# A change to a kernel

A Trainium2 kernel in raw Bass. Each change is traced through the code before it is run; then its result is given, and at the end why.

## The inputs

The reference program's inputs, by name, type and shape:

~~~text
x: float32 [1250, 768]
src: int32 [41250]
dst: int32 [41250]
L0_gnn_W1: float32 [1024, 768]
L0_gnn_att_src1: float32 [8, 128]
L0_gnn_att_dst1: float32 [8, 128]
L0_gnn_b1: float32 [1024]
L0_gnn_W2: float32 [768, 1024]
L0_gnn_att_src2: float32 [1, 768]
L0_gnn_att_dst2: float32 [1, 768]
L0_gnn_b2: float32 [768]
L0_ffn_phi: float32 [4, 1024, 768]
L0_ffn_w1: float32 [4, 768, 384]
L0_ffn_b1: float32 [4, 384]
L0_ffn_w2: float32 [4, 384, 768]
L0_ffn_b2: float32 [4, 768]
~~~

## The kernel

This version passes the check below. Parts that the changes do not touch are left out, as marked.

~~~python
import itertools
import math
import numpy as np
import concourse.bass as bass
from concourse import mybir
F32 = mybir.dt.float32
F16 = mybir.dt.float16
I32 = mybir.dt.int32
ALU = mybir.AluOpType
ACT = mybir.ActivationFunctionType
AX_X = mybir.AxisListType.X
ds = bass.ds
P = 128
N = 1250
NT = -(-N // P)
NP = NT * P
# ... lines 17 to 20 left out
D = 768
KD = D // P
HEADS = 8
C1 = HEADS * P
KC = C1 // P
EXPERTS = 4
SLOTS = 1024
HID = 384
KH = HID // P
ST = EXPERTS * SLOTS // P
STE = SLOTS // P
HALF = N // 2
BANK = 512
# ... lines 34 to 42 left out
STRIP = 32
STRIPS = P // STRIP
NO_NODE = 4095
MASK = 1e30
NONE = 2.0 ** -25
NONE_TIMES = MASK / 17.0
# ... lines 49 to 54 stand in the diff
    ((0, 0, 0, 3),), ((0, 0, 3, 2),), ((0, 0, 5, 3),), ((0, 0, 8, 2),), ((1, 0, 0, 3),), ((1, 0, 3, 4),),
)
S_NORM = 256.0
S_WEIGHT = 1024.0
S_ACT = 32.0
S_PROB = 4096.0
S_COMB = 1.0
S_TURN = 64.0
def at_least(eng, sem, value):
    if not isinstance(value, int) or value > 0:
        eng.wait_ge(sem, value)
def split_product(eng, out, lhs, rhs, first, last):
    (lh, ll), (rh, rl) = lhs, rhs
    eng.matmul(out, lh, rh, start=first, stop=False, skip_group_check=True)
    eng.matmul(out, lh, rl, start=False, stop=False, skip_group_check=True)
    return eng.matmul(out, ll, rh, start=False, stop=last, skip_group_check=True)
# ... lines 71 to 82 left out
        self.end, self.n = nc.sbuf_usable_end, 0
# ... lines 84 to 90 left out
def build(nc, x, edges, w1t, att1, gb1, w2t, att2, gb2, phi, fw1, fb1, fw2, fb2, out):
    mem = Memory(nc)
    taken = []
    def sem(name):
        taken.append(nc.alloc_semaphore(name=name))
        return taken[-1]
# ... lines 97 to 101 left out
    const = constants(nc, mem, sem)
    scratch = {
        "a1": nc.dram_tensor("a1_rows", [HEADS * NT, P], F32).ap(),
        "inv": nc.dram_tensor("inv_rows", [HEADS * len(DST_CHUNKS), BANK], F32).ap(),
        "a2": nc.dram_tensor("a2_rows", [2, NP], F32).ap(),
        "row_max": nc.dram_tensor("row_max_rows", [NT, P], F32).ap(),
        "logits": nc.dram_tensor("logits_t", [ST, P, N], F32).ap(),
        "x1": nc.dram_tensor("x1", [NP, D], F32).ap(),
# ... lines 110 to 114 left out
    mem.at = after_xw - NT * NP * 4
    ln_c = mem("ln_c", [P, NT, NP], F32)
    assert mem.at == after_xw
    mem.at = after_xw - NT * NP * 4
# ... lines 119 to 122 left out
    mem.at = after_xw + 2 * NP * 2
# ... lines 124 to 130 left out
    mem.at = temps
    in_s, in_bias = sem("in_s"), sem("in_bias")
    first_stage(nc, mem, early, sem, const, x, edges, w1t, att1, w2t, att2, gb1, h, nad1, scratch["a1"], s_row1,
                in_s, bias_col, in_bias, v2, ln_c)
    assert early.at <= after_xw
    mem.at = temps
    attend_heads(nc, mem, sem, const, ln_c, h, h1, nad1, s_row1, in_s, bias_col, in_bias, scratch["a1"],
                 scratch["inv"])
    new_part()
    mem.at = after_xw
# ... lines 141 to 144 left out
    mem.at = after_h1
    z = [mem(f"z_{q}", [P, NT, D], F16) for q in ("hi", "lo")]
    in_phi = [sem(f"in_phi{i}") for i in range(2)]
    ph_hi, ph_lo = sem("ph_hi"), sem("ph_lo")
    phf, ph, after_phi = second_layer(nc, mem, sem, const, ln_c, pt, h1t, z, v2, x2t, xw, w2t, fw1, gb2, x,
                                      scratch["a2"], scratch["x1"], phi, in_phi, ph_hi, ph_lo)
# ... lines 151 to 157 stand in the diff
    mem.at = base
# ... lines 159 to 165 stand in the diff
    mem.at = after_top
# ... lines 167 to 173 stand in the diff
    assert mem.at <= end_running
# ... lines 175 to 187 stand in the diff
    picks = mem("picks", [P, EXPERTS, EXPERTS], F32)
    one = mem("one", [P, 1], F32)
    ones = mem("ones", [P, P], F32)
    eps = mem("eps", [P, 1], F32)
    none = mem("none", [P, 1], F32)
    iota = mem("iota", [P, NP], F16)
    zeros = mem("zeros", [P, BANK], F16)
    filled, made = sem("const_filled"), sem("const_made")
    with nc.Block() as block:
        @block.gpsimd
        def _(eng):
            eng.memset(ident[:, :], 0.0).then_inc(filled, 1)
            eng.memset(picks[:, :, :], 0.0).then_inc(filled, 1)
            eng.memset(one[:, :], 1.0).then_inc(made, 1)
            eng.memset(ones[:, :], 1.0).then_inc(made, 1)
            eng.memset(eps[:, :], 1e-5).then_inc(made, 1)
            eng.memset(none[:, :], NONE).then_inc(made, 1)
            eng.memset(zeros[:, :], 0.0).then_inc(made, 1)
            eng.iota(iota[:, :], [[1, NP]], base=0, channel_multiplier=0,
                     allow_small_or_imprecise_dtypes=True).then_inc(made, 1)
            eng.wait_ge(filled, 2)
            eng.affine_select(out=ident[:, :], in_=ident[:, :], compare_op=ALU.not_equal, fill=1.0,
                              base=0, pattern=[[-1, P]], channel_multiplier=1).then_inc(made, 1)
            eng.affine_select(out=picks[:, :, :], in_=picks[:, :, :], compare_op=ALU.not_equal,
                              fill=1.0, base=0, pattern=[[1, EXPERTS], [-1, EXPERTS]],
                              channel_multiplier=0).then_inc(made, 1)
            eng.wait_ge(made, 8)
    return {"ident": ident, "picks": picks, "one": one, "ones": ones, "eps": eps, "none": none, "iota": iota, "zeros": zeros}
def first_stage(nc, mem, early, sem, const, rows, edges, w1t, att1, w2t, att2, bias, h, nad, a_rows, s_row, in_s,
                bias_col, in_bias, v2, ln_c):
    XS, XT, RING, PIECE = 4, 3, 3, 6
# ... lines 219 to 221 left out
    MOST = NT * -(-ET // GROUP)
    assert len(ON_DVE) == PIECES and PIECES % RING == 0
    early_at = early.at
    xs = early("xs", [P, XS, D], F32)
# ... lines 226 to 235 left out
    wt = [mem(f"wt_{q}", [P, KD, C1], F16) for q in ("hi", "lo")]
    after_wt = mem.at
    mem.at = wt_at
# ... lines 239 to 242 left out
    mem.at = after_wt - PIECE * HALF_PADDED * 2 // 32 * 32
# ... lines 244 to 246 left out
    mem.at = after_rows
    number = mem("number", [P, 3, N], F32)
    after_one = mem.at
    mem.at = after_wt
# ... lines 251 to 253 left out
    mem.at = after_one
# ... lines 255 to 258 left out
    dev, inv, rstd = (mem(n, [P, NT], F32) for n in ("dev", "inv", "rstd"))
# ... lines 260 to 273 left out
    mem.at = at_tiles
    minus_dst = mem("minus_dst", [P, ETP], F32)
    assert mem.at <= after_tiles
    mem.at = after_tiles
    tiles = mem("tiles", [P, NT], F16)
    ends = mem("ends", [P, 2 * NT], F32)
    top = mem("top", [2 * NT, 1], F32)
# ... lines 281 to 292 left out
    wt_hi, wt_lo = sem("fs_wt_hi"), sem("fs_wt_lo")
# ... lines 294 to 297 left out
    in_edges, iotas, pads, casts, prep = (
        sem("fs_in_edges"), sem("fs_iotas"), sem("fs_pads"), sem("fs_casts"), sem("fs_prep"))
# ... lines 300 to 376 left out
        def _(eng):
            eng.memset(level[:, :], LEVEL[0]).then_inc(levels, 1)
            eng.memset(minus_level[:, :], -LEVEL[1]).then_inc(levels, 1)
            eng.iota(up[:, :], [[1, ET]], base=1, channel_multiplier=0,
                     allow_small_or_imprecise_dtypes=True).then_inc(iotas, 1)
            eng.iota(down[:, :], [[-1, ET]], base=ET, channel_multiplier=0,
                     allow_small_or_imprecise_dtypes=True).then_inc(iotas, 1)
            eng.iota(tiles[:, :], [[1, NT]], base=0, channel_multiplier=0,
                     allow_small_or_imprecise_dtypes=True).then_inc(iotas, 1)
            eng.wait_ge(iotas, 3)
            eng.wait_ge(levels, 2)
            eng.wait_ge(casts, 7)
            for tile in range(3):
                eng.memset(number[:, tile, :], 0.0).then_inc(cleared, 1)
            eng.wait_ge(cleared, 3)
            eng.memset(number[:, 0, 0:1], 0.0).then_inc(number_ready, 2)
# ... lines 393 to 531 left out
            def finish(j):
                eng.wait_ge(ln_ready, j + 1)
                eng.scalar_tensor_tensor(ln_c[:, j, 0:N], lns[:, j % 2, :], NONE_TIMES, lns[:, j % 2, :],
                                         ALU.mult, ALU.min).then_inc(out_ready, 1)
# ... lines 536 to 689 left out
            def product(t):
                eng.wait_ge(x_lo, t + 1)
                if t >= 2:
                    eng.wait_ge(weighted_ready, t - 1)
                    eng.wait_ge(h_read, t - 1)
                for k in range(KD):
                    if t == 0:
                        eng.wait_ge(wt_lo, k + 1)
                    for c in range(2):
                        cols = slice(c * BANK, (c + 1) * BANK)
                        mm = split_product(eng, h_out(t)[:, cols], [q[:, t % XT, k, :] for q in xt],
                                           [q[:, k, cols] for q in wt], k == 0, k == KD - 1)
                mm.then_inc(h_done, 1)
# ... lines 703 to 755 left out
    STEPS = HEADS * NT
    RING = 3
# ... lines 758 to 760 left out
    top, neg_top, den, scaled, factor = (
        mem(n, [P, STEPS], F32) for n in ("top", "neg_top", "den", "scaled", "factor"))
    inv = mem("inv", [P, 2, BANK], F32)
# ... lines 764 to 767 left out
    pads, bias_ready = sem("at_pads"), sem("at_bias")
    relu_ready, base_ready, q_ready = sem("at_relu"), sem("at_base"), sem("at_q")
    neg_ready, p_ready, p_turned = sem("at_neg"), sem("at_p"), sem("at_pt")
# ... lines 771 to 824 left out
        def _(eng):
            eng.memset(q[:, :, N:NP], 0.0).then_inc(pads, 1)
            for k in range(STEPS):
                head, j = divmod(k, NT)
                eng.wait_ge(in_s, 16 * (head + 1))
                if k >= 2:
                    eng.wait_ge(q_ready, k - 1)
                eng.tensor_tensor(base[:, k % 2, 0:N], s_row[:, head % 2, 0:N], ln_c[:, j, 0:N], ALU.add)\
                   .then_inc(base_ready, 1)
# ... lines 834 to 929 left out
                        eng.tensor_scalar(spread[:, i * P:(i + 1) * P], const["ident"][:, :],
                                          factor[:, head * NT + a + i:head * NT + a + i + 1], None, ALU.mult)\
# ... lines 932 to 969 left out
def second_layer(nc, mem, sem, const, ln_c, pt, h1t, z, v2, x2t, xw, w2t, fw1, bias, x_in, a_rows, x_out, phi,
                 in_phi, ph_hi, ph_lo):
    RING = 4
# ... lines 973 to 979 left out
    mem.at = staged_at
    ew1f = mem("ew1f", [P, 2, W], F32)
    assert mem.at <= after_staged
    mem.at = after_staged
# ... lines 984 to 988 left out
    mem.at = after_soft - 2 * NP * 4
# ... lines 990 to 992 left out
    mem.at = after_staged
# ... lines 994 to 996 left out
    mem.at = after_soft
# ... lines 998 to 1000 left out
    dcol, nad, top, neg_top, den, scaled, factor = (
        mem(n, [P, NT], F32) for n in ("dcol", "nad", "top", "neg_top", "den", "scaled", "factor"))
# ... lines 1003 to 1006 left out
    in_w2 = [sem(f"sl_in_w2_{i}") for i in range(RING)]
# ... lines 1008 to 1010 left out
    nad_ready, relu_ready, base_ready, q_ready, neg_ready, p_ready = (
        sem("sl_nad"), sem("sl_relu"), sem("sl_base"), sem("sl_q"), sem("sl_neg"), sem("sl_p"))
# ... lines 1013 to 1025 left out
    with nc.psum_tensor("sl_a", [P, 3, BANK], F32) as turned3, \
            nc.psum_tensor("sl_b", [P, 5, BANK], F32) as five, nc.Block() as block:
        turned = turned3[:, :, :].rearrange("p b n -> p (b n)")
# ... lines 1029 to 1072 left out
        def _(eng):
            eng.memset(base[0:2, 1, N:NP], 0.0).then_inc(padded, 1)
            for j in range(NT):
                eng.wait_ge(in_s, 16)
                if j >= 2:
                    eng.wait_ge(q_ready, j - 1)
                eng.tensor_tensor(base[:, j % 2, :], s_row[:, :], ln_c[:, j, :], ALU.add)\
                   .then_inc(base_ready, 1)
# ... lines 1081 to 1266 left out
        def _(eng):
# ... lines 1268 to 1308 left out
            def turn_x2(j):
# ... lines 1310 to 1312 left out
                for k in range(KD):
                    mm = eng.transpose(x2_out[:, k * P:(k + 1) * P], normed[:, k * P:(k + 1) * P],
                                       const["ident"][:, :])
                mm.then_inc(x2_turned, 1)
            def inputs(j):
# ... lines 1318 to 1320 left out
                for k in range(KD):
                    if j == 0:
                        eng.wait_ge(ew1_lo, k + 1)
                    for c in range(W // BANK):
                        cols = slice(c * BANK, (c + 1) * BANK)
                        mm = split_product(eng, xw_out(j)[:, cols], [h[:, k, j * P:(j + 1) * P] for h in x2t],
# ... lines 1327 to 1338 left out
def dispatch(nc, mem, sem, const, x2t, xw, phi, fb1, running_max, hid, logits, slots_top, max_rows,
# ... lines 1340 to 1346 left out
    mem.at = after_phi
    neg = mem("neg", [P, 2], F32)
    den = mem("den", [P, 4], F32)
    inv = mem("inv", [P, 2], F32)
    g, g1, g2, th = (mem(n, [P, HID], F32) for n in ("g", "g1", "g2", "th"))
    kept = [sem(f"di_kept{i}") for i in range(2)]
    in_bias, zeroed, max_set, max_ready = (
        sem("di_in_bias"), sem("di_zeroed"), sem("di_max_set"), sem("di_max"))
# ... lines 1355 to 1360 stand in the diff
        sem("di_pt_hi"), sem("di_pt_lo"), sem("di_h"), sem("di_inv"), sem("di_gelu"), sem("di_th"))
    twice, hid_hi, hid_lo = sem("di_twice"), sem("di_hid_hi"), sem("di_hid_lo")
    max_turned, max_col, max_turned2, max_row, row_kept, in_top = (
# ... lines 1364 to 1366 left out
    top = mem("top", [P, 2], F32)
    with (
        nc.psum_tensor("di_l", [P, 3 * BANK], F32) as lp,
        nc.psum_tensor("di_t", [P, 3 * BANK], F32) as tp,
        nc.psum_tensor("di_h", [P, 2, BANK], F32) as hp,
        nc.Block() as block,
    ):
# ... lines 1374 to 1384 left out
        def _(eng):
            eng.dma_start(bias[:, :], fb1.to_broadcast([P, EXPERTS * HID])).then_inc(in_bias, 16)
            def step(s, u):
                w = (u + 1) % 2
                if s == -1:
                    eng.dma_start(phf[:, 1, :, :], phi[1, :, :, :]).then_inc(in_phi[1], 16)
                elif valid(s + 2):
                    eng.wait_ge(ph_lo, s + 1)
                    eng.dma_start(phf[:, u, :, :], phi[ds(s + 2, 1), :, :, :]).then_inc(in_phi[u], 16)
                if valid(s):
                    eng.wait_ge(lg_ready, s + 1)
                    eng.dma_start(logits[ds(s, 1), :, :], lg[:, u, :]).then_inc(kept[u], 16)
                if here(s):
                    at_least(eng, h_done, s)
                    for half, made in enumerate((pn_hi, pn_lo)):
                        eng.wait_ge(made, s + 1)
                        eng.dma_start_transpose(pt[half][:, :, :], pn[half][:, :]).then_inc(in_pt[half], 16)
            for s in range(-1, ST):
                step(s, s % 2)
            eng.wait_ge(l_done, ST)
# ... lines 1405 to 1411 stand in the diff
            eng.wait_ge(row_kept, 16)
            eng.dma_start(slots_top[:, :].rearrange("p (t n) -> p t n", t=NT),
                          max_rows.unsqueeze(0).to_broadcast([P, NT, P])).then_inc(in_top, 16)
            for u in range(2):
# ... lines 1416 to 1427 stand in the diff
                w = (u + 1) % 2
                if logits_end(s):
                    eng.wait_ge(turned_ready, 1)
                    eng.wait_ge(h_done, ST - 1)
                    eng.activation(pt[0][:, :, :].rearrange("p t n -> p (t n)"), tp[:, 0:NP],
                                   ACT.Copy, scale=S_PROB).then_inc(pt_hi, 1)
# ... lines 1434 to 1438 left out
                if logits_end(s):
                    eng.wait_ge(max_turned2, 1)
                    eng.activation(top_row[:, :], lp[0:NT, NP:NP + P], ACT.Copy, bias=-math.log(S_PROB))\
                       .then_inc(max_row, 1)
                if here(s - 2):
                    eng.wait_ge(gel, 4 * (s - 1))
                    at_least(eng, hid_hi, s - 2)
                    eng.activation(th[:, :], g2[:, :], ACT.Tanh, scale=0.7978845608028654)\
# ... lines 1447 to 1453 stand in the diff
                    at_least(eng, max_ready, s - 1)
                    at_least(eng, top_ready, s - 1)
                    at_least(eng, p_ready, s - 1)
                    at_least(eng, kept[u], 16 * ((s - u) // 2))
                    eng.activation(lg[:, u, :], lp[:, 0:N], ACT.Copy, scale=1.0 / (S_NORM * S_WEIGHT))\
                       .then_inc(lg_ready, 1)
                if valid(s):
# ... lines 1461 to 1464 left out
                    eng.activation(p[:, 0:N], lg[:, u, :], ACT.Exp, bias=neg[:, u:u + 1],
                                   accum_out=den[:, u:u + 1]).then_inc(p_ready, 1)
                if here(s):
                    eng.wait_ge(p_ready, s + 1)
                    at_least(eng, in_pt[0], 16 * s)
                    eng.activation(pn[0][:, 0:N], p[:, 0:N], ACT.Copy, scale=S_PROB).then_inc(pn_hi, 1)
            run(eng, step)
        @block.vector
        def _(eng):
            eng.wait_ge(in_bias, 16)
            eng.wait_ge(max_set, 1)
            def step(s, u):
# ... lines 1477 to 1492 left out
                if valid(s - 2):
                    k = s - 2
                    expert = k // STE
# ... lines 1496 to 1500 left out
                if here(s - 2):
                    eng.wait_ge(gel, 4 * k + 1)
                    eng.tensor_tensor(g1[:, :], g[:, :], g[:, :], ALU.mult).then_inc(gel, 1)
# ... lines 1504 to 1507 left out
                    eng.tensor_tensor(g2[:, :], g1[:, :], g[:, :], ALU.mult).then_inc(gel, 1)
                if here(s - 2):
                    k = s - 2
                    eng.wait_ge(th_ready, k + 1)
                    eng.scalar_tensor_tensor(g1[:, :], th[:, :], 1.0, g[:, :], ALU.add, ALU.mult)\
# ... lines 1513 to 1519 stand in the diff
                    at_least(eng, neg_ready, s - 1)
                    eng.tensor_reduce(top[:, u:u + 1], lg[:, u, :], AX_X, ALU.max).then_inc(top_ready, 1)
                    eng.wait_ge(top_ready, s + 1)
                    at_least(eng, p_ready, s - 1)
                    eng.tensor_scalar(neg[:, u:u + 1], top[:, u:u + 1], -1.0, None, ALU.mult)\
# ... lines 1525 to 1528 left out
                if valid(s):
                    eng.wait_ge(p_ready, s + 1)
                    at_least(eng, gel, 4 * (s - 1))
                    eng.reciprocal(inv[:, u:u + 1], den[:, u:u + 1]).then_inc(inv_ready, 1)
                    eng.wait_ge(inv_ready, 2 * s + 1)
                    eng.tensor_scalar(inv[:, u:u + 1], inv[:, u:u + 1], 1.0 / (S_PROB * S_ACT), None,
                                      ALU.mult).then_inc(inv_ready, 1)
# ... lines 1536 to 1545 left out
        def _(eng):
            eng.wait_ge(zeroed, 3)
            def step(s, u):
                w = (u + 1) % 2
                if valid(s):
                    eng.wait_ge(ph_lo, s + 1)
                    at_least(eng, lg_ready, s)
                    for k in range(KD):
                        for a, n in CHUNKS:
                            mm = split_product(eng, lp[:, a:a + n], [q[:, u, k, :] for q in ph],
# ... lines 1556 to 1558 left out
                if logits_end(s):
                    eng.wait_ge(p_ready, ST)
                    for t in range(NT):
                        mm = eng.transpose(tp[:, t * P:(t + 1) * P], p[:, t * P:(t + 1) * P],
                                           const["ident"][:, :])
                    mm.then_inc(turned_ready, 1)
                if logits_end(s):
                    eng.wait_ge(max_ready, ST)
                    eng.wait_ge(lg_ready, ST)
                    for t in range(NT):
                        mm = eng.transpose(lp[:, t * P:(t + 1) * P], running_max[:, t * P:(t + 1) * P],
                                           const["ident"][:, :])
                    mm.then_inc(max_turned, 1)
                if valid(s - 1):
                    expert = (s - 1) // STE
                    if logits_end(s):
                        eng.wait_ge(pt_lo, 1)
                    else:
                        for arrived in in_pt:
                            eng.wait_ge(arrived, 16 * s)
                    at_least(eng, gel, 4 * (s - 3) + 1)
                    for t in range(NT):
                        if logits_end(s) and t == NT // 2:
                            eng.wait_ge(max_col, 1)
                            eng.transpose(lp[0:NT, NP:NP + P], top_col[:, :], const["ident"][:, :])\
                               .then_inc(max_turned2, 1)
                        mm = split_product(eng, hp[:, w, 0:HID], [q[:, t, :] for q in pt],
                                           [q[:, t, ds(expert * HID, HID)] for q in xw],
                                           t == 0, t == NT - 1)
                    mm.then_inc(h_done, 1)
# ... lines 1589 to 1724 stand in the diff
                eng.tensor_tensor(g1[:, :], g[:, :], g[:, :], ALU.mult).then_inc(gel, 1)
                eng.wait_ge(gel, 4 * k + 2)
                eng.tensor_scalar(g1[:, :], g1[:, :], 0.044715, 1.0, ALU.mult, ALU.add).then_inc(gel, 1)
                eng.wait_ge(gel, 4 * k + 3)
                eng.tensor_tensor(g2[:, :], g1[:, :], g[:, :], ALU.mult).then_inc(gel, 1)
            def last_twice():
                eng.wait_ge(th_ready, ST)
# ... lines 1732 to 1808 stand in the diff
            return yp[:, u, :].rearrange("p (c n) -> p c n", c=2)[:, :, 0:G]
        def pairs(x, u):
            return x[:, u, :].rearrange("p (c n) -> p c n", c=2)
        def store(eng, t):
            rows = min(P, N - t * P)
            eng.wait_ge(y_ready, t + 1)
# ... lines 1815 to 1847 stand in the diff
        def _(eng):
            for k in range(K):
                eng.wait_ge(wt_hi, k + 1)
# ... lines 1851 to 1878 stand in the diff
                    for c in range(2):
                        split_product(eng, yp[:, u, c * BANK:c * BANK + G],
                                      [q[:, k, ds(t * P, P)] for q in comb],
                                      [q[:, k, c * G:(c + 1) * G] for q in wt], k == 0, False)
# ... lines 1883 to 1894 stand in the diff
    import concourse.bacc as bacc
    from concourse.bass_utils import run_bass_kernel_spmd
    given = {k.removeprefix("L0_"): np.asarray(v) for k, v in inputs.items()}
    x = np.zeros((NP, D), np.float32)
    x[:N] = given["x"]
# ... lines 1900 to 1922 left out
~~~

## The check

Each version is built for the chip and then run in the instruction-level simulator with its race detector on. The run must end, and the outputs must be finite and agree with the reference within bounds. A version can fail by a data race, a semaphore race, a deadlock, NaN or inf, wrong values, a read of memory that it has not written, or a refusal by the build. The simulator fills memory that was never written with NaN and refuses most reads of bytes that still belong to an earlier tile.

## Change 1, to the kernel above

~~~diff
--- before.py
+++ after.py
@@ -49,6 +49,7 @@
 TINY = 1e-16
 THIRD = 418
 EARLY_LOADS = 2
+FIRST_HALF = 640
 DST_CHUNKS = ((0, 4), (4, 3), (7, 3))
 PRODUCTS = (
     ((1, 1, 7, 3),), ((2, 1, 0, 3),), ((2, 1, 3, 4),), ((2, 1, 7, 3),),
@@ -151,7 +152,7 @@
     mem.at = temps
     running_max = mem("running_max", [P, NP], F32)
     end_running = mem.at
-    hid = [mem(f"hid_{q}", [P, ST, HID], F16) for q in ("hi", "lo")]
+    hid = [mem("hid_hi", [P, ST, HID + 2], F16), mem("hid_lo", [P, ST, HID], F16)]
     end_hid = mem.at
     slots_top = mem("slots_top", [P, NP], F32)
     after_top = mem.at
@@ -159,7 +160,7 @@
     comb = [mem(f"comb_{q}", [P, EXPERTS * KH, NP], F16) for q in ("hi", "lo")]
     end_comb = mem.at
     assert end_comb == after_xw
-    logits_in = mem("logits_in", [P, STE // 2, 2, HALF], F32)
+    logits_in = mem("logits_in", [P, STE // 2, 2, FIRST_HALF], F32)
     after_logits = mem.at
     assert after_logits <= temps
     in_logits = [sem(f"co_in{i}") for i in range(STE // 2)]
@@ -167,7 +168,8 @@
     last = dispatch(nc, mem, sem, const, x2t, xw, phi, fb1, running_max, hid, scratch["logits"], slots_top,
                     scratch["row_max"], phf, ph, after_phi, in_phi, ph_hi, ph_lo, logits_in, in_logits)
     mem.at = after_top
-    slot_sums = mem("slot_sums", [EXPERTS * STRIPS, NP], F32)
+    sums = mem("sums", [P, NT, EXPERTS], F32)
+    rows = [mem(f"rows_{q}", [P, NT // 2, HID], F16) for q in ("hi", "lo")]
     after_sums = mem.at
     mem.at = after_logits
     wf2 = [mem(f"wf2_{k}", [P, D], F32) for k in range((end_running - mem.at) // (D * 4))]
@@ -175,13 +177,14 @@
     mem.at = after_sums
     in_w2 = sem("in_expert_w2")
     late_at = (nc.sbuf_usable_end - (EXPERTS * KH - len(wf2)) * D * 4) // 64 * 64
-    wf2, sums_dram, sums_kept, pads = combine(nc, mem, sem, slots_top, hid, comb, slot_sums, logits_in, scratch["logits"], wf2, late_at, fw2,
-                  in_w2, in_logits, last)
+    wf2, sum_read, in_comb = combine(nc, mem, sem, slots_top, hid, comb, sums, rows, logits_in, scratch["logits"], wf2,
+                                     late_at, fw2, in_w2, in_logits, last)
     mem.at = end_running
     wt2 = [mem(f"wt2_{q}", [P, EXPERTS * KH, D], F16) for q in ("hi", "lo")]
     assert mem.at <= end_hid
     mem.at = after_sums
-    expert_outputs(nc, mem, sem, comb, slot_sums, sums_dram, sums_kept, pads, wf2, wt2, in_w2, fb2, scratch["x1"], out)
+    expert_outputs(nc, mem, sem, comb, sums, sum_read, in_comb, wf2, wt2, in_w2, fb2, scratch["x1"], out,
+                   const["ident"])
     assert mem.at <= late_at
 def constants(nc, mem, sem):
     ident = mem("ident", [P, P], F32)
@@ -1355,6 +1358,7 @@
     l_done, lg_ready = sem("di_l"), sem("di_lg")
     top_ready, neg_ready, p_ready, turned_ready = (
         sem("di_top"), sem("di_neg"), sem("di_p"), sem("di_turned"))
+    ones_set = sem("di_ones_set")
     pn_hi, pn_lo = sem("di_pn_hi"), sem("di_pn_lo")
     in_pt = [sem(f"di_in_pt_{q}") for q in ("hi", "lo")]
     pt_hi, pt_lo, h_done, inv_ready, gel, th_ready = (
@@ -1405,7 +1409,7 @@
             for u in range(2):
                 eng.wait_ge(kept[u], 16 * (EARLY_LOADS * 2 // 2))
             for i in range(EARLY_LOADS):
-                eng.dma_start(logits_in[:, i, :, :], logits[2 * i:2 * i + 2, :, 0:HALF]
+                eng.dma_start(logits_in[:, i, :, :], logits[2 * i:2 * i + 2, :, 0:FIRST_HALF]
                               .rearrange("s p n -> p s n")).then_inc(in_logits[i], 16)
             eng.wait_ge(max_row, 1)
             eng.dma_start(max_rows, top_row[:, :]).then_inc(row_kept, 16)
@@ -1416,12 +1420,14 @@
                 eng.wait_ge(kept[u], 16 * (ST // 2))
         @block.gpsimd
         def _(eng):
+            eng.memset(hid[0][:, :, HID:HID + 1], 1.0).then_inc(ones_set, 1)
             eng.memset(p[:, N:NP], 0.0).then_inc(zeroed, 1)
             for half in pn:
                 eng.memset(half[:, N:NP], 0.0).then_inc(zeroed, 1)
             eng.memset(running_max[:, :], -3e38).then_inc(max_set, 1)
             eng.wait_ge(max_set, 1)
             eng.wait_ge(zeroed, 3)
+            eng.wait_ge(ones_set, 1)
         @block.scalar
         def _(eng):
             def step(s, u):
@@ -1447,7 +1453,7 @@
                        .then_inc(th_ready, 1)
                 if here(s - 2):
                     eng.wait_ge(twice, s - 1)
-                    eng.activation(hid[0][:, ds(s - 2, 1), :], g1[:, :], ACT.Copy, scale=S_ACT / 2)\
+                    eng.activation(hid[0][:, ds(s - 2, 1), 0:HID], g1[:, :], ACT.Copy, scale=S_ACT / 2)\
                        .then_inc(hid_hi, 1)
                 if valid(s):
                     eng.wait_ge(l_done, s + 1)
@@ -1513,7 +1519,7 @@
                        .then_inc(twice, 1)
                     eng.wait_ge(hid_hi, k + 1)
                     eng.scalar_tensor_tensor(hid[1][:, ds(k, 1), :], g1[:, :], S_ACT / 2,
-                                             hid[0][:, ds(k, 1), :], ALU.mult, ALU.subtract)\
+                                             hid[0][:, ds(k, 1), 0:HID], ALU.mult, ALU.subtract)\
                        .then_inc(hid_lo, 1)
                 if valid(s):
                     eng.wait_ge(lg_ready, s + 1)
@@ -1589,136 +1595,142 @@
             run(eng, step)
     return {"g": g, "g1": g1, "g2": g2, "th": th, "gel": gel, "th_ready": th_ready, "twice": twice,
             "hid_hi": hid_hi, "hid_lo": hid_lo, "in_top": in_top}
-def combine(nc, mem, sem, top, hid, comb, slot_sums, lt, logits, wf, late_at, fw2, in_w, in_l, last):
+def combine(nc, mem, sem, top, hid, comb, sums, rows, lt, logits, wf, late_at, fw2, in_w, in_l, last):
     STEPS = STE // 2
     GROUPS = 2 * EXPERTS
-    COLS = ((0, 320), (320, HALF - 320))
-    p = mem("p", [P, 2, 2, HALF], F32)
-    ps = [mem(f"ps_{q}", [P, 2, 2, HALF], F16) for q in ("hi", "lo")]
-    ones = mem("ones", [P, STRIP], F16)
-    sum_row = mem("sum_row", [P, 2, HALF], F32)
+    TILES = NT // 2
+    TOTAL = GROUPS * TILES
+    RING = 8
+    p = mem("p", [P, 2, 2, FIRST_HALF], F32)
+    ps = [mem(f"ps_{q}", [P, 2, 2, FIRST_HALF], F16) for q in ("hi", "lo")]
     assert mem.at <= late_at
     mem.at = late_at
     wf = wf + [mem(f"wf2_{k}", [P, D], F32) for k in range(len(wf), EXPERTS * KH)]
-    sums_dram = nc.dram_tensor("slot_sums", [EXPERTS * STRIPS, N], F32).ap()
     g, g1, g2, th = (last[n] for n in ("g", "g1", "g2", "th"))
     gel, th_ready, twice, hid_hi, hid_lo = (last[n] for n in ("gel", "th_ready", "twice", "hid_hi", "hid_lo"))
-    sub_ready, p_ready, hi_ready, lo_ready, ones_ready = (
-        sem("co_sub"), sem("co_p"), sem("co_hi"), sem("co_lo"), sem("co_ones"))
-    used, bank_done, row_read = sem("co_used"), sem("co_bank"), sem("co_row_read")
-    c_hi, c_lo, pads = sem("co_chi"), sem("co_clo"), sem("co_pads")
-    sums_kept = [sem(f"co_sums_kept{i}") for i in range(2)]
+    sub_ready, p_ready, hi_ready, lo_ready = sem("co_sub"), sem("co_p"), sem("co_hi"), sem("co_lo")
+    used, bank_done = sem("co_used"), sem("co_bank")
+    c_hi, c_lo, sum_read = sem("co_chi"), sem("co_clo"), sem("co_sum_read")
+    in_comb = [sem(f"co_in_comb{t}") for t in range(TILES)]
     unscale = S_COMB / (S_PROB * S_ACT)
-    BLOCKS = [(ht, c) for ht in range(KH) for c in range(2)]
-    def groups(eng, steps, finish):
-        def one(G, v, more):
-            for i in range(1, STEPS):
-                steps(G, v, i)
-            if more:
-                steps(G + 1, 1 - v, 0)
-            finish(G, v)
-        steps(0, 0, 0)
-        one(0, 0, True)
-        one(1, 1, True)
-        with eng.Fori(1, GROUPS // 2 - 1) as pair:
-            one(2 * pair, 0, True)
-            one(2 * pair + 1, 1, True)
-        one(GROUPS - 2, 0, True)
-        one(GROUPS - 1, 1, False)
-    with (
-        nc.psum_tensor("co_c", [P, len(BLOCKS), BANK], F32) as cp,
-        nc.psum_tensor("co_s", [P, 2, BANK], F32) as sp,
-        nc.Block() as block,
-    ):
+    def part(G):
+        half, expert = divmod(G, EXPERTS)
+        return half * FIRST_HALF, FIRST_HALF if half == 0 else N - FIRST_HALF, expert
+    def done_with(eng, k):
+        G, i = divmod(k, STEPS)
+        if i == STEPS - 1:
+            eng.wait_ge(bank_done, TILES * (G + 1))
+        else:
+            eng.wait_ge(used, (STEPS - 1) * G + i + 1)
+    def walk(step, evict):
+        step(0, 0)
+        for G in range(GROUPS):
+            for i in range(2 if G else 1, STEPS):
+                step(G, i)
+            if G + 1 < GROUPS:
+                step(G + 1, 0)
+            for t in range(TILES - 1):
+                evict(G, t)
+            if G + 1 < GROUPS:
+                step(G + 1, 1)
+            evict(G, TILES - 1)
+    with nc.psum_tensor("co_c", [P, RING, BANK], F32) as cp, nc.Block() as block:
         @block.sync
         def _(eng):
-            def load(G, v, i):
-                at_least(eng, sub_ready, STEPS * (G - 1) + i + 1)
-                half, expert = G // EXPERTS, G % EXPERTS
-                eng.dma_start(lt[:, i, :, :],
-                              logits[ds(expert * STE + 2 * i, 2), :, ds(half * HALF, HALF)]
-                              .rearrange("s p n -> p s n")).then_inc(in_l[i], 16)
+            def load(G, i):
+                a, w, expert = part(G)
+                if G >= 1:
+                    eng.wait_ge(sub_ready, STEPS * (G - 1) + i + 1)
+                slots = expert * STE + 2 * i
+                eng.dma_start(lt[:, i, :, 0:w], logits[slots:slots + 2, :, a:a + w].rearrange("s p n -> p s n"))\
+                   .then_inc(in_l[i], 16)
+            def turn(G):
+                a, w, expert = part(G)
+                for t in range(TILES):
+                    m = TILES * G + t
+                    for q, made in enumerate((c_hi, c_lo)):
+                        eng.wait_ge(made, m + 1)
+                        eng.dma_start_transpose(comb[q][:, expert * KH:(expert + 1) * KH, a + t * P:a + (t + 1) * P],
+                                                rows[q][:, t, :]).then_inc(in_comb[t], 16)
             for G in range(GROUPS):
                 for i in range(EARLY_LOADS if G == 0 else 1, STEPS):
-                    load(G, G % 2, i)
+                    load(G, i)
                 if G + 1 < GROUPS:
-                    load(G + 1, (G + 1) % 2, 0)
+                    load(G + 1, 0)
                 if G == 2:
                     eng.wait_ge(hid_lo, ST)
                 if 1 <= G < GROUPS - 1:
                     for k in range(2 * G - 2, 2 * G):
                         eng.dma_start(wf[k][:, :], fw2[:, k, :]).then_inc(in_w, 16)
-        @block.gpsimd
-        def _(eng):
-            for q in comb:
-                eng.memset(q[:, :, N:NP], 0.0).then_inc(pads, 1)
-            eng.memset(slot_sums[:, :], 1.0).then_inc(pads, 1)
-            eng.memset(ones[:, :], 1.0).then_inc(ones_ready, 1)
-            eng.wait_ge(pads, 3)
+                if G >= 1:
+                    turn(G - 1)
+            turn(GROUPS - 1)
         @block.scalar
         def _(eng):
-            def step(G, v, i):
+            def step(G, i):
                 k = STEPS * G + i
                 u = i % 2
+                w = part(G)[1]
                 eng.wait_ge(sub_ready, k + 1)
-                eng.activation(p[:, u, :, :], p[:, u, :, :], ACT.Exp).then_inc(p_ready, 1)
+                eng.activation(p[:, u, :, 0:w], p[:, u, :, 0:w], ACT.Exp).then_inc(p_ready, 1)
                 eng.wait_ge(p_ready, k + 1)
-                at_least(eng, used, k - 1)
-                eng.activation(ps[0][:, u, :, :], p[:, u, :, :], ACT.Copy).then_inc(hi_ready, 1)
-                if isinstance(G, int) and G == 0 and i == 2:
+                if k >= 2:
+                    done_with(eng, k - 2)
+                eng.activation(ps[0][:, u, :, 0:w], p[:, u, :, 0:w], ACT.Copy).then_inc(hi_ready, 1)
+                if G == 0 and i == 2:
                     eng.wait_ge(gel, 4 * ST)
                     eng.activation(th[:, :], g2[:, :], ACT.Tanh, scale=0.7978845608028654).then_inc(th_ready, 1)
-                if isinstance(G, int) and G == 0 and i == 3:
+                if G == 0 and i == 3:
                     eng.wait_ge(twice, ST)
-                    eng.activation(hid[0][:, ST - 1, :], g1[:, :], ACT.Copy, scale=S_ACT / 2).then_inc(hid_hi, 1)
-            def finish(G, v):
-                half, expert = G // EXPERTS, G % EXPERTS
-                for n, (ht, c) in enumerate(BLOCKS):
-                    a, w = COLS[c]
-                    eng.wait_ge(bank_done, len(BLOCKS) * G + n + 1)
-                    eng.activation(comb[0][:, ds(expert * KH + ht, 1), ds(half * HALF + a, w)],
-                                   cp[:, n, 0:w], ACT.Copy, scale=unscale).then_inc(c_hi, 1)
-                eng.wait_ge(used, STEPS * (G + 1))
-                at_least(eng, sums_kept[v], 8 * (G - v))
-                for c, (a, w) in enumerate(COLS):
-                    eng.activation(sum_row[:, v, a:a + w], sp[:, c, 0:w], ACT.Copy,
-                                   scale=S_COMB / S_PROB)\
-                       .then_inc(row_read, 1)
-                eng.wait_ge(row_read, 2 * G + 2)
-                eng.dma_start(sums_dram[ds(expert * STRIPS, STRIPS), ds(half * HALF, HALF)],
-                              sum_row[0:P:STRIP, v, :]).then_inc(sums_kept[v], 16)
-            groups(eng, step, finish)
+                    eng.activation(hid[0][:, ST - 1, 0:HID], g1[:, :], ACT.Copy, scale=S_ACT / 2).then_inc(hid_hi, 1)
+            def evict(G, t):
+                m = TILES * G + t
+                a, w, expert = part(G)
+                eng.wait_ge(bank_done, m + 1)
+                if G >= 1:
+                    eng.wait_ge(in_comb[t], 32 * G)
+                eng.activation(sums[:, a // P + t, expert:expert + 1], cp[:, m % RING, HID:HID + 1], ACT.Copy,
+                               scale=S_COMB / S_PROB).then_inc(sum_read, 1)
+                eng.activation(rows[0][:, t, :], cp[:, m % RING, 0:HID], ACT.Copy, scale=unscale).then_inc(c_hi, 1)
+            walk(step, evict)
         @block.vector
         def _(eng):
             def subtract(G, i):
                 k = STEPS * G + i
-                half = G // EXPERTS
                 u = i % 2
+                a, w, expert = part(G)
                 eng.wait_ge(in_l[i], 16 * (G + 1))
-                at_least(eng, lo_ready, k - 1)
-                eng.tensor_tensor(p[:, u, :, :], lt[:, i, :, :],
-                                  top[:, ds(half * HALF, HALF)].unsqueeze(1)
-                                  .to_broadcast([P, 2, HALF]), ALU.subtract).then_inc(sub_ready, 1)
-            def step(G, v, i):
+                if k >= 2:
+                    eng.wait_ge(lo_ready, k - 1)
+                eng.tensor_tensor(p[:, u, :, 0:w], lt[:, i, :, 0:w],
+                                  top[:, a:a + w].unsqueeze(1).to_broadcast([P, 2, w]), ALU.subtract)\
+                   .then_inc(sub_ready, 1)
+            def step(G, i):
                 k = STEPS * G + i
                 u = i % 2
+                w = part(G)[1]
                 if i < STEPS - 1 and i != 1:
                     subtract(G, i + 1)
-                elif i == STEPS - 1 and not (isinstance(G, int) and G + 1 == GROUPS):
+                elif i == STEPS - 1 and G + 1 < GROUPS:
                     subtract(G + 1, 0)
                 eng.wait_ge(hi_ready, k + 1)
-                eng.tensor_tensor(ps[1][:, u, :, :], p[:, u, :, :], ps[0][:, u, :, :], ALU.subtract)\
+                eng.tensor_tensor(ps[1][:, u, :, 0:w], p[:, u, :, 0:w], ps[0][:, u, :, 0:w], ALU.subtract)\
                    .then_inc(lo_ready, 1)
                 if i == 1:
                     subtract(G, 2)
-            def finish(G, v):
-                half, expert = G // EXPERTS, G % EXPERTS
-                for n, (ht, c) in enumerate(BLOCKS):
-                    a, w = COLS[c]
-                    eng.wait_ge(c_hi, len(BLOCKS) * G + n + 1)
-                    place = (slice(None), ds(expert * KH + ht, 1), ds(half * HALF + a, w))
-                    eng.scalar_tensor_tensor(comb[1][place], cp[:, n, 0:w], unscale, comb[0][place],
-                                             ALU.mult, ALU.subtract).then_inc(c_lo, 1)
+                if G == 0 and i == 1:
+                    last_inputs()
+                if G == 0 and i == 2:
+                    last_twice()
+                if G == 1 and i == 1:
+                    last_low()
+            def evict(G, t):
+                m = TILES * G + t
+                eng.wait_ge(c_hi, m + 1)
+                if G >= 1:
+                    eng.wait_ge(in_comb[t], 32 * G)
+                eng.scalar_tensor_tensor(rows[1][:, t, :], cp[:, m % RING, 0:HID], unscale, rows[0][:, t, :],
+                                         ALU.mult, ALU.subtract).then_inc(c_lo, 1)
             def last_inputs():
                 k = ST - 1
                 eng.wait_ge(gel, 4 * k + 1)
@@ -1732,77 +1744,59 @@
                 eng.scalar_tensor_tensor(g1[:, :], th[:, :], 1.0, g[:, :], ALU.add, ALU.mult).then_inc(twice, 1)
             def last_low():
                 eng.wait_ge(hid_hi, ST)
-                eng.scalar_tensor_tensor(hid[1][:, ST - 1, :], g1[:, :], S_ACT / 2, hid[0][:, ST - 1, :],
+                eng.scalar_tensor_tensor(hid[1][:, ST - 1, :], g1[:, :], S_ACT / 2, hid[0][:, ST - 1, 0:HID],
                                          ALU.mult, ALU.subtract).then_inc(hid_lo, 1)
             eng.wait_ge(last["in_top"], 16)
             subtract(0, 0)
-            step(0, 0, 0)
+            walk(step, evict)
+        @block.tensor
+        def _(eng):
             for G in range(GROUPS):
-                for i in range(1, STEPS):
-                    step(G, G % 2, i)
-                    if G == 0 and i == 1:
-                        last_inputs()
-                    if G == 0 and i == 2:
-                        last_twice()
-                    if G == 1 and i == 1:
-                        last_low()
-                if G + 1 < GROUPS:
-                    step(G + 1, (G + 1) % 2, 0)
-                finish(G, G % 2)
-        @block.tensor
-        def _(eng):
-            eng.wait_ge(ones_ready, 1)
-            def group(G, v):
-                expert = G % EXPERTS
+                expert = part(G)[2]
+                if G == 2:
+                    eng.wait_ge(hid_lo, ST)
                 for i in range(STEPS):
-                    k = STEPS * G + i
-                    eng.wait_ge(lo_ready, k + 1)
-                    for n, (ht, c) in enumerate(BLOCKS):
-                        a, w = COLS[c]
-                        if i == 0:
-                            at_least(eng, c_lo, len(BLOCKS) * (G - 1) + n + 1)
+                    eng.wait_ge(lo_ready, STEPS * G + i + 1)
+                    for t in range(TILES):
+                        m = TILES * G + t
+                        bank = m % RING
+                        if i == 0 and m >= RING:
+                            eng.wait_ge(c_lo, m - RING + 1)
+                            eng.wait_ge(sum_read, m - RING + 1)
                         for s in range(2):
-                            last = split_product(
-                                eng, cp[:, n, 0:w],
-                                [q[:, ds(expert * STE + 2 * i + s, 1), ht * P:(ht + 1) * P] for q in hid],
-                                [q[:, i % 2, s, a:a + w] for q in ps],
-                                i == 0 and s == 0, i == STEPS - 1 and s == 1)
+                            slot = expert * STE + 2 * i + s
+                            high, low = (q[:, i % 2, s, t * P:(t + 1) * P] for q in ps)
+                            begin, end = i == 0 and s == 0, i == STEPS - 1 and s == 1
+                            eng.matmul(cp[:, bank, 0:HID + 1], high, hid[0][:, slot, 0:HID + 1],
+                                       start=begin, stop=False, skip_group_check=True)
+                            eng.matmul(cp[:, bank, 0:HID], high, hid[1][:, slot, :],
+                                       start=False, stop=False, skip_group_check=True)
+                            mm = eng.matmul(cp[:, bank, 0:HID + 1], low, hid[0][:, slot, 0:HID + 1],
+                                            start=False, stop=end, skip_group_check=True)
                         if i == STEPS - 1:
-                            last.then_inc(bank_done, 1)
-                    if i == 0:
-                        at_least(eng, row_read, 2 * G)
-                    for c, (a, w) in enumerate(COLS):
-                        for n, (s, q) in enumerate(itertools.product(range(2), ps)):
-                            mm = eng.matmul(sp[STRIP * n:STRIP * (n + 1), c, 0:w], ones[:, :],
-                                            q[:, i % 2, s, a:a + w], start=i == 0, stop=i == STEPS - 1,
-                                            skip_group_check=True)
-                    mm.then_inc(used, 1)
-            group(0, 0)
-            group(1, 1)
-            eng.wait_ge(hid_lo, ST)
-            with eng.Fori(1, GROUPS // 2) as pair:
-                group(2 * pair, 0)
-                group(2 * pair + 1, 1)
-    return wf, sums_dram, sums_kept, pads
-def expert_outputs(nc, mem, sem, comb, slot_sums, sums_dram, sums_kept, pads, wf, wt, in_w, fb2, x1, out):
+                            mm.then_inc(bank_done, 1)
+                    if i < STEPS - 1:
+                        mm.then_inc(used, 1)
+    return wf, sum_read, in_comb
+def expert_outputs(nc, mem, sem, comb, sums, sum_read, in_comb, wf, wt, in_w, fb2, x1, out, ident):
     K = EXPERTS * KH
     G = D // 2
-    R = EXPERTS * STRIPS
+    R = EXPERTS
     bf = mem("bf", [R, D], F32)
     bt = [mem(f"bt_{q}", [R, D], F16) for q in ("hi", "lo")]
     st = [mem(f"st_{q}", [R, NP], F16) for q in ("hi", "lo")]
-    ones = mem("ones", [R, 2], F16)
     xs = mem("xs", [P, 2, D], F32)
     y = mem("y", [P, 2, D], F32)
-    inv = mem("inv", [P, 2], F32)
-    in_b, sums_in = sem("eo_in_b"), sem("eo_sums_in")
+    total = mem("total", [P, NT], F32)
+    inv = mem("inv", [P, 2, NT], F32)
+    in_b = sem("eo_in_b")
     in_x, kept = [sem(f"eo_in_x{i}") for i in range(2)], [sem(f"eo_kept{i}") for i in range(2)]
-    ones_ready, small_hi, small_lo, wt_hi, wt_lo = (
-        sem("eo_ones"), sem("eo_small_hi"), sem("eo_small_lo"), sem("eo_wt_hi"), sem("eo_wt_lo"))
+    turned, small_hi, small_lo, wt_hi, wt_lo = (
+        sem("eo_turned"), sem("eo_small_hi"), sem("eo_small_lo"), sem("eo_wt_hi"), sem("eo_wt_lo"))
     done, inv_ready, y_ready = sem("eo_done"), sem("eo_inv"), sem("eo_y")
     with (
         nc.psum_tensor("eo_y", [P, 2, 2 * BANK], F32) as yp,
-        nc.psum_tensor("eo_r", [P, 2, BANK], F32) as rp,
+        nc.psum_tensor("eo_s", [P, 3 * BANK], F32) as tp,
         nc.Block() as block,
     ):
         def banks(u):
@@ -1815,33 +1809,24 @@
             eng.dma_start(out[t * P:t * P + rows, :], y[0:rows, t % 2, :]).then_inc(kept[t % 2], 16)
         @block.sync
         def _(eng):
-            eng.dma_start(bf[:, :], fb2.unsqueeze(1).to_broadcast([EXPERTS, STRIPS, D]))\
-               .then_inc(in_b, 16)
+            eng.dma_start(bf[:, :], fb2).then_inc(in_b, 16)
             for t in range(NT):
                 u = t % 2
                 if t >= 2:
                     eng.wait_ge(y_ready, t - 1)
                 eng.dma_start(xs[:, u, :], x1[t * P:(t + 1) * P, :]).then_inc(in_x[u], 16)
-                if t == 1:
-                    eng.wait_ge(pads, 3)
-                    for q in sums_kept:
-                        eng.wait_ge(q, 16 * EXPERTS)
-                    eng.dma_start(slot_sums[:, 0:N], sums_dram).then_inc(sums_in, 16)
                 if t >= 1:
                     store(eng, t - 1)
             store(eng, NT - 1)
             for u in range(2):
                 eng.wait_ge(kept[u], 16 * (NT // 2))
-        @block.gpsimd
-        def _(eng):
-            eng.memset(ones[:, :], 1.0).then_inc(ones_ready, 1)
         @block.scalar
         def _(eng):
             eng.wait_ge(in_w, 16 * K)
             for k in range(K):
                 eng.activation(wt[0][:, k, :], wf[k][:, :], ACT.Copy, scale=S_WEIGHT).then_inc(wt_hi, 1)
-            eng.wait_ge(sums_in, 16)
-            eng.activation(st[0][:, :], slot_sums[:, :], ACT.Copy).then_inc(small_hi, 1)
+            eng.wait_ge(turned, 1)
+            eng.activation(st[0][:, :], tp[0:R, 0:NP], ACT.Copy).then_inc(small_hi, 1)
             eng.wait_ge(in_b, 16)
             eng.activation(bt[0][:, :], bf[:, :], ACT.Copy, scale=S_WEIGHT).then_inc(small_hi, 1)
         @block.vector
@@ -1851,28 +1836,37 @@
                 eng.scalar_tensor_tensor(wt[1][:, k, :], wf[k][:, :], S_WEIGHT, wt[0][:, k, :],
                                          ALU.mult, ALU.subtract).then_inc(wt_lo, 1)
             eng.wait_ge(small_hi, 2)
-            eng.tensor_tensor(st[1][:, :], slot_sums[:, :], st[0][:, :], ALU.subtract)\
-               .then_inc(small_lo, 1)
+            eng.tensor_tensor(st[1][:, :], tp[0:R, 0:NP], st[0][:, :], ALU.subtract).then_inc(small_lo, 1)
             eng.scalar_tensor_tensor(bt[1][:, :], bf[:, :], S_WEIGHT, bt[0][:, :], ALU.mult,
                                      ALU.subtract).then_inc(small_lo, 1)
+            eng.wait_ge(sum_read, 2 * EXPERTS * (NT // 2))
+            eng.tensor_reduce(total[:, :], sums[:, :, :], AX_X, ALU.add).then_inc(inv_ready, 1)
+            eng.wait_ge(inv_ready, 1)
+            eng.reciprocal(inv[:, 0, :], total[:, :]).then_inc(inv_ready, 1)
+            eng.wait_ge(inv_ready, 2)
+            eng.tensor_scalar(inv[:, 1, :], inv[:, 0, :], 1.0 / S_WEIGHT, None, ALU.mult).then_inc(inv_ready, 1)
+            eng.wait_ge(inv_ready, 3)
             for t in range(NT):
                 u = t % 2
                 eng.wait_ge(done, t + 1)
-                eng.reciprocal(inv[:, u:u + 1], rp[:, u, 0:1]).then_inc(inv_ready, 1)
-                eng.wait_ge(inv_ready, 2 * t + 1)
-                eng.tensor_scalar(inv[:, u:u + 1], inv[:, u:u + 1], 1.0 / S_WEIGHT, None, ALU.mult)\
-                   .then_inc(inv_ready, 1)
-                eng.wait_ge(inv_ready, 2 * t + 2)
                 eng.wait_ge(in_x[u], 16 * (t // 2 + 1))
                 if t >= 2:
                     eng.wait_ge(kept[u], 16 * (t // 2))
-                eng.scalar_tensor_tensor(pairs(y, u), banks(u), inv[:, u:u + 1], pairs(xs, u),
+                eng.scalar_tensor_tensor(pairs(y, u), banks(u), inv[:, 1, t:t + 1], pairs(xs, u),
                                          ALU.mult, ALU.add).then_inc(y_ready, 1)
         @block.tensor
         def _(eng):
-            eng.wait_ge(ones_ready, 1)
+            eng.wait_ge(sum_read, 2 * EXPERTS * (NT // 2))
+            for t in range(NT):
+                mm = eng.transpose(tp[0:R, t * P:(t + 1) * P], sums[:, t, :], ident[:, :])
+            mm.then_inc(turned, 1)
+            for arrived in in_comb:
+                eng.wait_ge(arrived, 32 * EXPERTS)
             def tile(t, u):
                 at_least(eng, y_ready, t - 1)
+                if isinstance(t, int) and t == 1:
+                    for arrived in in_comb:
+                        eng.wait_ge(arrived, 32 * 2 * EXPERTS)
                 for k in range(K):
                     if isinstance(t, int) and t == 0:
                         eng.wait_ge(wt_lo, k + 1)
@@ -1883,12 +1877,9 @@
                 if isinstance(t, int) and t == 0:
                     eng.wait_ge(small_lo, 2)
                 for c in range(2):
-                    split_product(eng, yp[:, u, c * BANK:c * BANK + G],
-                                  [q[:, ds(t * P, P)] for q in st],
-                                  [q[:, c * G:(c + 1) * G] for q in bt], False, True)
-                for n, q in enumerate(st):
-                    last = eng.matmul(rp[:, u, 0:2], q[:, ds(t * P, P)], ones[:, :],
-                                      start=n == 0, stop=n == 1)
+                    last = split_product(eng, yp[:, u, c * BANK:c * BANK + G],
+                                         [q[:, ds(t * P, P)] for q in st],
+                                         [q[:, c * G:(c + 1) * G] for q in bt], False, True)
                 last.then_inc(done, 1)
             rolled(eng, tile, 0, 2, NT, NT)
 def kernel(**inputs):
~~~

### Trace

1. Hunks in order.
- `FIRST_HALF = 640` is added.
- `hid_hi` grows to `[P, ST, HID + 2]`, and `logits_in` to width 640.
- `slot_sums` gives way to `sums [P, 10, 4]` F32 and `rows_hi/lo [P, 5, 384]` F16, and the call signatures change.
- Dispatch gains `ones_set`, a memset of column `HID`, slices `0:HID`, and wider early loads.
- `combine` is rewritten. Nodes now sit on PSUM partitions, with an 8-bank ring, a ones column for the sums, semaphores `sum_read` and `in_comb[5]`, and DMA transposes into `comb`.
- `expert_outputs` uses R=4, transposes `sums` into `tp`, forms `inv` once for all tiles, and drops the `rp` matmuls and the `ones` memset.

2. Sizes.
- `hid` adds 32*2*2 = 128 B. `logits_in` goes from 20000 to 20480 B.
- From `after_top`, `combine` used 5120 + 10000 + 10000 + 64 + 5000 = 30184 B. Now it uses 160 + 7680 + 10240 + 10240 = 28320 B.
- `expert_outputs` used 5120 + 3072 + 3072 + 5120 + 4 + 12288 + 8 = 28684 B. Now it uses 7840 + 3072 + 3072 + 5120 + 12288 + 40 + 80 = 31512 B, 1328 B past the old peak.
- Does `assert mem.at <= late_at` hold? `base` and `temps` are in omitted lines, so the total cannot be formed.
- A rough layout (about 4.7 KB of constants, 61440 for `xw`, 30720 for `x2t`, 5120, 49280, 5120) puts the new end near 188 KB. With five early `wf2` tiles, seven late ones take 21504 B of about 208 KiB, which puts `late_at` near 191.5 KB. It plausibly fits but is not proven.

3. Does the larger `logits_in` cut `len(wf2)`? If `temps` lies 30720 B past `after_xw`, the gap is 10240 + 5120 = 15360 = 5*3072, still five. If it dropped by one, the late area would simply grow. Loads cover k=0..11 for G=1..6 either way, and `in_w` reaches 192 = 16*K.

4. Ones column. The memset covers column 384 of all 32 slots, and gpsimd waits on `ones_set` inside the dispatch block. ACT and DVE now touch `0:HID` only. The first reader is the PE in the next block. Column 385 is never read, since the matmuls take `0:HID + 1`. The late slot 31 write also stays within `0:HID`.

5. PSUM group. Output [128, 385] F32 is 1540 B, inside one 2048 B bank. The first matmul in a bank has `start=begin` and covers all 385 columns. The second adds on 384, the third on 385. Each group owns its bank, so no other group's start clears its written bits, the hazard that the Trainium skill's PSUM page describes. Column 384 gets (hi+lo)·1, the needed sum.

6. Ring. Tile m uses bank m%8. G=0 fills 0..4. G=1 takes m=5,6,7 freely, then m=8 waits `c_lo` and `sum_read` at 1, and m=9 at 2. G=7 has m=35..39 and waits for 28..32. Could DVE still be reading the bank? `c_lo` covers DVE, and DVE waited for `c_hi` m+1, which follows both ACT reads in its FIFO. The same chain keeps ACT and DVE from reading that bank together.

7. `ps` reuse. ACT at k waits on k-2.
- k=2 waits `used` 1.
- k=5 (G=1, i=1) waits on k=3, `bank_done` 5.
- k=6 waits on k=4, `used` 4 = 3*1+0+1. PE increments `used` three times a group, so the count agrees.
- k=31 waits on k=29, `used` 3*7+1+1 = 23, and this is reached.

DVE writes `ps[1]` only after `hi_ready`, so it inherits this wait. `p` is guarded by `lo_ready` k-1.

8. Deadlock question for `walk`.
- ACT runs (0,0..3), (1,0), evicts (0,0..3), (1,1), evict (0,4), (1,2).
- (1,1) waits `bank_done` 5, which needs only `lo_ready` 4.
- PE's step (1,0) needs evicts (0,0) and (0,1). ACT does these before (1,2), which waits `used` 4. No cycle.
- DVE uses the same order, and the subtractions stay in k order: 0, 1, 2, 3, then (G+1, 0) at the start of step 3.

9. SP order.
- Iteration G loads (G,1..3) and (G+1,0), then runs `turn(G-1)`, which needs the evicts of G-1. Those come before step (G,2) on ACT and DVE.
- Step (G,1) ends with `subtract(G, 2)`, whose load precedes the turn.
- `subtract(G+1,0)` in step (G,3) needs a load that waits `sub_ready` 4G+1, met in step (G-1,3).
- G=2 waits `hid_lo` 32. `last_low` follows step (1,1) and comes before evict (0,4), so it closes.
- ACT's tanh in (0,2) waits for `gel` from `last_inputs` after (0,1), and `last_twice` follows. This is acyclic.

10. `rows` and `in_comb`. For tile t, the hi and lo transposes add 32 per group. ACT and DVE wait `32 * G` before overwriting. Could the next group's DMA fill a wait early? It is issued only after `c_hi` m+1, and ACT reached that after the full 32G. The Trainium skill's DMA page says that only the full count means the data has landed, and full counts are used here. All transposes in `combine` issue from SP, one stream.

11. Transpose operands. The source is [128, 384] F16 and the destination [128, 3, 128] with row step NP. The orientation matches `pt` from `pn`. The strided destination is new in the printed lines. Its offsets are multiples of 256 B, and 2560 B between blocks meets the 32-byte rule.

12. Tail. In half 1, w=610, but tile 4 reads `ps` columns 512:640. Is 610:640 unwritten? Groups 0..3 wrote 640 columns in both slots of both buffers, so the bytes are finite old values. They form nodes 1250..1279. These sit on separate output rows, and `store` keeps `rows = 98` for t=9. All `comb` and `sums` bytes are written, so losing the pads is harmless.

13. Removed waits: `pads`, `sums_kept`, `sums_in`, `ones_ready`, `row_read`. Their consumers are gone. `sums` is read after `sum_read` 40 = 2*4*5 on both PE and DVE.

14. `expert_outputs`.
- `transpose(tp[0:R, ...], sums[:, t, :], ident)` gives [4,128] at 512 B steps, four per bank and none crossing. ACT reads after `turned`, DVE after `small_hi` 2. DVE takes one PSUM input.
- `total` reduces four experts. `inv[:, 1, t:t+1]` is complete after `inv_ready` 3.
- PE waits `in_comb` 128 for tile 0 and 256 before tile 1. This relies on `rolled` passing int 1; its body is omitted, but the arguments 0, 2, NT, NT suggest that two trips are peeled. Tiles 5..9 read the second half afterwards.
- `mem.at = after_sums` lies past `rows`, so late transposes do not meet `bf` or `xs`. `wt2` over `hid` is written after ACT passed `bank_done` 40.
- The scales are unchanged: S_COMB/S_PROB for sums, 1/S_WEIGHT at the end.

15. No fault is found in the printed lines. The riskiest new access is the overwrite of `rows` while transposes read it, closed by `eng.wait_ge(in_comb[t], 32 * G)`. What remains uncertain is the hidden space total and the builder's view of the strided transpose destination. The forecast is a pass, with a build refusal as the main alternative.

Verdict before the run: it passes the check (chance of passing: 80 in 100).

### Result

The version produced NaN or inf.

~~~text
NonfiniteError: inv_151_20353 has 3 nonfinite elements, 0.234375%
~~~

## Trying a fix

The message names `inv`: 3 of 1280 elements, 0.234375%. `inv[:, 0, :]` has 128 * 10 = 1280, so the fault likely lies in `reciprocal` of `total`. In groups 4 to 7, w is 610, yet tile 4 reads `ps` columns 610:640. They still hold group 3's weights for nodes 610 to 639, from steps 2 and 3 only, the last writers of the two buffers. These padding rows need not contain their node's maximum. Where all such weights round to zero in F16, the four `sums` are zero and the reciprocal is inf. The old code set padding sums to 1.0; the change dropped that. A repair can keep padding divisors above zero. A floor of `TINY` on `total` does so without touching `ps`, and the products there are zero too. No other printed reciprocal reads these sums.

~~~diff
--- before.py
+++ after.py
@@ -1843,8 +1843,10 @@
             eng.tensor_reduce(total[:, :], sums[:, :, :], AX_X, ALU.add).then_inc(inv_ready, 1)
             eng.wait_ge(inv_ready, 1)
+            eng.tensor_scalar(total[:, :], total[:, :], TINY, None, ALU.max).then_inc(inv_ready, 1)
+            eng.wait_ge(inv_ready, 2)
             eng.reciprocal(inv[:, 0, :], total[:, :]).then_inc(inv_ready, 1)
-            eng.wait_ge(inv_ready, 2)
+            eng.wait_ge(inv_ready, 3)
             eng.tensor_scalar(inv[:, 1, :], inv[:, 0, :], 1.0 / S_WEIGHT, None, ALU.mult).then_inc(inv_ready, 1)
-            eng.wait_ge(inv_ready, 3)
+            eng.wait_ge(inv_ready, 4)
             for t in range(NT):
                 u = t % 2
~~~

With the floor, a zero total gives 1e16, and its zero products leave the padding row equal to `xs`. Real nodes include their maximum, so their totals are near 1 or more and stay as they were. The smallest nonzero F16 weight gives a total near 1.5e-11, above `TINY`. The semaphore steps run 1 to 4 on DVE alone, and no space is added. The remaining risk is a later fault that the early stop hid. Chance of passing: 88 in 100.

The patched version passed the check.

The pass confirms the cause: with the zero totals floored, no nonfinite value is left (not run on a chip). The patch quiets the check more than it changes the result, since stored rows come out as before and tile 4 still reads the stale `ps` columns in half 1. It gives up no overlap between engines and no part of the change. Writing positive weights into those columns before groups 4 to 7 read them is another place to mend; zeros there would leave every padding total zero. The 1.5e-11 in the try counts one read of the weight: a stale weight is read in two steps of each of four groups, so the smallest nonzero padding total is near 1.2e-10, still above `TINY`.

## Why change 1 failed

The deciding rule is that the checker can refuse a nonfinite value, stored or not. Before the change, `eng.memset(slot_sums[:, :], 1.0)` kept the pad divisors positive. On a chip the stored output would not be harmed: `y[0:rows, t % 2, :]` stores 98 rows of the last tile, and the Trainium skill's VectorE page says that each partition lane is independent (not run).

The trace in hindsight. Step 12 went wrong. It found the unrewritten `ps` columns, called them "finite old values", and took losing the pads to be harmless. It asked only whether the bytes were written and whether the rows were stored, not whether their sum could be zero. Step 14 then passed `inv[:, 1, t:t+1]` without asking what divisor it came from.

Step 15's "No fault is found in the printed lines" and its forecast of a pass were wrong for the same reason.

Step 13 is right that the consumers of the removed waits are gone, but it looked only at the waits. The removed memset of `slot_sums` also supplied a value, and the load overwrote only `slot_sums[:, 0:N]`.

The printed code showed the danger: `ACT.Exp` of a logit minus a node's maximum, raised by the factor `S_PROB` through the bias on `top_row`, is cast to F16, and the new reciprocal covers the pad nodes' totals too. That zeros were possible could be read there; how many occur depends on the data. The patched version puts the floor between the sum and the reciprocal. The sizes in step 2 and the semaphore counts in steps 6, 7 and 10 recount correctly.

To carry over. When a change removes a fill that kept padding nonzero and a reciprocal still covers the padding, work out the padded divisor itself, since a written and finite zero still gives inf and the checker looks at intermediates that are never stored.
